# FFN layer re-pipelined across units, with a separate semaphore for the key matmul; Mamba vector-engine work moved between scan steps

A Trainium2 kernel in raw Bass, reviewed for correctness before it was run.

## The reference

~~~python
import numpy as np
import jax
import jax.numpy as jnp
def _softmax(x, axis=-1):
    return jax.nn.softmax(x, axis=axis)
def _gelu(x):
    return jax.nn.gelu(x, approximate=True)
def _silu(x):
    return jax.nn.silu(x)
def _sigmoid(x):
    return jax.nn.sigmoid(x)
def _layernorm(x, axis=-1, eps=1e-05):
    m = jnp.mean(x, axis=axis, keepdims=True)
    v = jnp.var(x, axis=axis, keepdims=True)
    return (x - m) / jnp.sqrt(v + eps)
def _scatter_add(tgt, idx, src, axis=0):
    return tgt.at[idx].add(src)
def _segment_sum(src, seg, n):
    return jax.ops.segment_sum(src, seg, n)
kernel_name = 'mk_hybrid_d1_jaxref_r8_60295c'
def setup_inputs(seed: int=0):
    np.random.seed(seed)
    _w = jnp.asarray
    def _L0_attn_a_setup():
        import jax, jax.numpy as jnp
        import numpy as np
        MODEL_DIM = 128
        NUM_HEADS = 16
        HEAD_DIM = MODEL_DIM // NUM_HEADS
        EPS = 1e-12
        CHUNK = 128
        def _pos_elu(t):
            return jax.nn.elu(t) + 1.0
        def _linear_attention(q, k, v):
            b, h, l, d = q.shape
            nc = l // CHUNK
            qc = jnp.moveaxis(q.reshape(b, h, nc, CHUNK, d), 2, 0)
            kc = jnp.moveaxis(k.reshape(b, h, nc, CHUNK, d), 2, 0)
            vc = jnp.moveaxis(v.reshape(b, h, nc, CHUNK, d), 2, 0)
            mask = jnp.tril(jnp.ones((CHUNK, CHUNK), dtype=q.dtype))
            def step(carry, inp):
                S, z = carry
                qb, kb, vb = inp
                scores = jnp.einsum('bhcd,bhsd->bhcs', qb, kb) * mask
                num = jnp.einsum('bhcd,bhde->bhce', qb, S) + jnp.einsum('bhcs,bhse->bhce', scores, vb)
                den = jnp.einsum('bhcd,bhd->bhc', qb, z) + scores.sum(-1)
                out = num / den[..., None] + EPS
                S = S + jnp.einsum('bhsd,bhse->bhde', kb, vb)
                z = z + kb.sum(axis=2)
                return ((S, z), out)
            S0 = jnp.zeros((b, h, d, d), dtype=q.dtype)
            z0 = jnp.zeros((b, h, d), dtype=q.dtype)
            _, outs = jax.lax.scan(step, (S0, z0), (qc, kc, vc))
            return jnp.moveaxis(outs, 0, 1).transpose(0, 3, 1, 2, 4).reshape(b, h * 0 + l // l, 0, 0) if False else outs
        key = jax.random.key(seed)
        kx, kq, kk, kv, ko = jax.random.split(key, 5)
        b, l = (4, 512)
        x = jax.random.normal(kx, (b, l, MODEL_DIM), dtype=jnp.float32)
        Wq = 0.02 * jax.random.normal(kq, (MODEL_DIM, MODEL_DIM), dtype=jnp.float32)
        Wk = 0.02 * jax.random.normal(kk, (MODEL_DIM, MODEL_DIM), dtype=jnp.float32)
        Wv = 0.02 * jax.random.normal(kv, (MODEL_DIM, MODEL_DIM), dtype=jnp.float32)
        Wo = 0.02 * jax.random.normal(ko, (MODEL_DIM, MODEL_DIM), dtype=jnp.float32)
        return {'x': x, 'Wq': Wq, 'Wk': Wk, 'Wv': Wv, 'Wo': Wo}
    _L0_attn_a_in = _L0_attn_a_setup()
    def _L0_attn_b_setup():
        import jax, jax.numpy as jnp
        import numpy as np
        DIM = 128
        D_STATE = 16
        D_CONV = 4
        EXPAND = 2
        D_INNER = EXPAND * DIM
        B = 4
        L = 256
        def _forward(x, W_in, conv_w, conv_b, W_xproj, W_dt, b_dt, A_log, Dp, W_out):
            Bb, Ll, _ = x.shape
            xz = x @ W_in
            xc, z = jnp.split(xz, 2, axis=-1)
            xc = jnp.transpose(xc, (0, 2, 1))
            xc = jax.lax.conv_general_dilated(xc, conv_w, window_strides=(1,), padding=((D_CONV - 1, 0),), dimension_numbers=('NCH', 'OIH', 'NCH'), feature_group_count=D_INNER)
            xc = xc + conv_b[None, :, None]
            xc = jnp.transpose(xc, (0, 2, 1))
            xc = jax.nn.silu(xc)
            B_ssm = (xc @ W_xproj)[..., D_STATE:]
            delta = jax.nn.softplus(xc @ W_dt + b_dt)
            A = -jnp.exp(A_log)
            deltaA = jnp.exp(delta[..., None] * A)
            dx = delta * xc
            def step(s, t):
                dA_t, dx_t, B_t, x_t = t
                s = dA_t * s + dx_t[:, :, None] * B_t[:, None, :]
                y = jnp.einsum('bdn,bn->bd', s, B_t) + Dp * x_t
                return (s, y)
            s0 = jnp.zeros((Bb, D_INNER, D_STATE), x.dtype)
            _, ys = jax.lax.scan(step, s0, (jnp.transpose(deltaA, (1, 0, 2, 3)), jnp.transpose(dx, (1, 0, 2)), jnp.transpose(B_ssm, (1, 0, 2)), jnp.transpose(xc, (1, 0, 2))))
            y = jnp.transpose(ys, (1, 0, 2)) * jax.nn.silu(z)
            return y @ W_out
        key = jax.random.key(seed)
        ks = jax.random.split(key, 7)
        def rn(k, shape, scale):
            return jax.random.normal(k, shape, dtype=jnp.float32) * scale
        x = jax.random.normal(ks[0], (B, L, DIM), dtype=jnp.float32)
        W_in = rn(ks[1], (DIM, 2 * D_INNER), DIM ** (-0.5))
        conv_w = rn(ks[2], (D_INNER, 1, D_CONV), D_CONV ** (-0.5))
        conv_b = jnp.zeros((D_INNER,), jnp.float32)
        W_xproj = rn(ks[3], (D_INNER, 2 * D_STATE), D_INNER ** (-0.5))
        W_dt = rn(ks[4], (D_INNER, D_INNER), D_INNER ** (-0.5))
        b_dt = jnp.zeros((D_INNER,), jnp.float32)
        A_log = jnp.log(jnp.broadcast_to(jnp.arange(1, D_STATE + 1, dtype=jnp.float32), (D_INNER, D_STATE)))
        Dp = jnp.ones((D_INNER,), jnp.float32)
        W_out = rn(ks[5], (D_INNER, DIM), D_INNER ** (-0.5))
        return dict(x=x, W_in=W_in, conv_w=conv_w, conv_b=conv_b, W_xproj=W_xproj, W_dt=W_dt, b_dt=b_dt, A_log=A_log, Dp=Dp, W_out=W_out)
    _L0_attn_b_in = _L0_attn_b_setup()
    def _L0_ffn_setup():
        import jax, jax.numpy as jnp
        import numpy as np
        DIM = 128
        def _reference_tuple_inner(x, W_r, W_k, W_v, mu_r, mu_k):
            B, T, C = x.shape
            x_prev = jnp.concatenate([jnp.zeros((B, 1, C), x.dtype), x[:, :-1, :]], axis=1)
            xr = mu_r * x + (1.0 - mu_r) * x_prev
            xk = mu_k * x + (1.0 - mu_k) * x_prev
            r = jax.nn.sigmoid(jnp.einsum('btc,dc->btd', xr, W_r))
            k = jnp.einsum('btc,dc->btd', xk, W_k)
            k_act = jnp.square(jax.nn.relu(k))
            out = r * jnp.einsum('btc,dc->btd', k_act, W_v)
            new_state = x[:, -1, :]
            return (out, new_state)
        key = jax.random.key(seed)
        ks = jax.random.split(key, 6)
        B, T, C = (8, 256, DIM)
        x = jax.random.normal(ks[0], (B, T, C), dtype=jnp.float32)
        s = 1.0 / np.sqrt(C)
        W_r = jax.random.uniform(ks[1], (C, C), jnp.float32, -s, s)
        W_k = jax.random.uniform(ks[2], (C, C), jnp.float32, -s, s)
        W_v = jax.random.uniform(ks[3], (C, C), jnp.float32, -s, s)
        mu_r = jax.random.uniform(ks[4], (C,), jnp.float32)
        mu_k = jax.random.uniform(ks[5], (C,), jnp.float32)
        return {'x': x, 'W_r': W_r, 'W_k': W_k, 'W_v': W_v, 'mu_r': mu_r, 'mu_k': mu_k}
    _L0_ffn_in = _L0_ffn_setup()
    _d = {'L0_attn_a_x': _L0_attn_a_in['x'], 'L0_attn_a_Wq': _L0_attn_a_in['Wq'], 'L0_attn_a_Wk': _L0_attn_a_in['Wk'], 'L0_attn_a_Wv': _L0_attn_a_in['Wv'], 'L0_attn_a_Wo': _L0_attn_a_in['Wo'], 'L0_attn_b_W_in': _L0_attn_b_in['W_in'], 'L0_attn_b_conv_w': _L0_attn_b_in['conv_w'], 'L0_attn_b_conv_b': _L0_attn_b_in['conv_b'], 'L0_attn_b_W_xproj': _L0_attn_b_in['W_xproj'], 'L0_attn_b_W_dt': _L0_attn_b_in['W_dt'], 'L0_attn_b_b_dt': _L0_attn_b_in['b_dt'], 'L0_attn_b_A_log': _L0_attn_b_in['A_log'], 'L0_attn_b_Dp': _L0_attn_b_in['Dp'], 'L0_attn_b_W_out': _L0_attn_b_in['W_out'], 'L0_ffn_W_r': _L0_ffn_in['W_r'], 'L0_ffn_W_k': _L0_ffn_in['W_k'], 'L0_ffn_W_v': _L0_ffn_in['W_v'], 'L0_ffn_mu_r': _L0_ffn_in['mu_r'], 'L0_ffn_mu_k': _L0_ffn_in['mu_k']}
    _x0 = _d['L0_attn_a_x']
    _d['L0_attn_a_x'] = jax.random.normal(jax.random.fold_in(jax.random.key(seed), 1), (32, 256, 128), dtype=_x0.dtype)
    del _x0
    return _d
def reference(L0_attn_a_x, L0_attn_a_Wq, L0_attn_a_Wk, L0_attn_a_Wv, L0_attn_a_Wo, L0_attn_b_W_in, L0_attn_b_conv_w, L0_attn_b_conv_b, L0_attn_b_W_xproj, L0_attn_b_W_dt, L0_attn_b_b_dt, L0_attn_b_A_log, L0_attn_b_Dp, L0_attn_b_W_out, L0_ffn_W_r, L0_ffn_W_k, L0_ffn_W_v, L0_ffn_mu_r, L0_ffn_mu_k):
    def _L0_attn_a_ref(x, Wq, Wk, Wv, Wo):
        import jax, jax.numpy as jnp
        import numpy as np
        MODEL_DIM = 128
        NUM_HEADS = 16
        HEAD_DIM = MODEL_DIM // NUM_HEADS
        EPS = 1e-12
        CHUNK = 128
        def _pos_elu(t):
            return jax.nn.elu(t) + 1.0
        def _linear_attention(q, k, v):
            b, h, l, d = q.shape
            nc = l // CHUNK
            qc = jnp.moveaxis(q.reshape(b, h, nc, CHUNK, d), 2, 0)
            kc = jnp.moveaxis(k.reshape(b, h, nc, CHUNK, d), 2, 0)
            vc = jnp.moveaxis(v.reshape(b, h, nc, CHUNK, d), 2, 0)
            mask = jnp.tril(jnp.ones((CHUNK, CHUNK), dtype=q.dtype))
            def step(carry, inp):
                S, z = carry
                qb, kb, vb = inp
                scores = jnp.einsum('bhcd,bhsd->bhcs', qb, kb) * mask
                num = jnp.einsum('bhcd,bhde->bhce', qb, S) + jnp.einsum('bhcs,bhse->bhce', scores, vb)
                den = jnp.einsum('bhcd,bhd->bhc', qb, z) + scores.sum(-1)
                out = num / den[..., None] + EPS
                S = S + jnp.einsum('bhsd,bhse->bhde', kb, vb)
                z = z + kb.sum(axis=2)
                return ((S, z), out)
            S0 = jnp.zeros((b, h, d, d), dtype=q.dtype)
            z0 = jnp.zeros((b, h, d), dtype=q.dtype)
            _, outs = jax.lax.scan(step, (S0, z0), (qc, kc, vc))
            return jnp.moveaxis(outs, 0, 1).transpose(0, 3, 1, 2, 4).reshape(b, h * 0 + l // l, 0, 0) if False else outs
        b, l, D = x.shape
        h, d = (NUM_HEADS, HEAD_DIM)
        q = (x @ Wq.T).reshape(b, l, h, d).transpose(0, 2, 1, 3)
        k = (x @ Wk.T).reshape(b, l, h, d).transpose(0, 2, 1, 3)
        v = (x @ Wv.T).reshape(b, l, h, d).transpose(0, 2, 1, 3)
        q = _pos_elu(q)
        k = _pos_elu(k)
        outs = _linear_attention(q, k, v)
        nc = l // CHUNK
        attn = outs.transpose(1, 0, 3, 2, 4).reshape(b, l, D)
        return attn @ Wo.T
    def _L0_attn_b_ref(x, W_in, conv_w, conv_b, W_xproj, W_dt, b_dt, A_log, Dp, W_out):
        import jax, jax.numpy as jnp
        import numpy as np
        DIM = 128
        D_STATE = 16
        D_CONV = 4
        EXPAND = 2
        D_INNER = EXPAND * DIM
        B = 4
        L = 256
        def _forward(x, W_in, conv_w, conv_b, W_xproj, W_dt, b_dt, A_log, Dp, W_out):
            Bb, Ll, _ = x.shape
            xz = x @ W_in
            xc, z = jnp.split(xz, 2, axis=-1)
            xc = jnp.transpose(xc, (0, 2, 1))
            xc = jax.lax.conv_general_dilated(xc, conv_w, window_strides=(1,), padding=((D_CONV - 1, 0),), dimension_numbers=('NCH', 'OIH', 'NCH'), feature_group_count=D_INNER)
            xc = xc + conv_b[None, :, None]
            xc = jnp.transpose(xc, (0, 2, 1))
            xc = jax.nn.silu(xc)
            B_ssm = (xc @ W_xproj)[..., D_STATE:]
            delta = jax.nn.softplus(xc @ W_dt + b_dt)
            A = -jnp.exp(A_log)
            deltaA = jnp.exp(delta[..., None] * A)
            dx = delta * xc
            def step(s, t):
                dA_t, dx_t, B_t, x_t = t
                s = dA_t * s + dx_t[:, :, None] * B_t[:, None, :]
                y = jnp.einsum('bdn,bn->bd', s, B_t) + Dp * x_t
                return (s, y)
            s0 = jnp.zeros((Bb, D_INNER, D_STATE), x.dtype)
            _, ys = jax.lax.scan(step, s0, (jnp.transpose(deltaA, (1, 0, 2, 3)), jnp.transpose(dx, (1, 0, 2)), jnp.transpose(B_ssm, (1, 0, 2)), jnp.transpose(xc, (1, 0, 2))))
            y = jnp.transpose(ys, (1, 0, 2)) * jax.nn.silu(z)
            return y @ W_out
        return _forward(x, W_in, conv_w, conv_b, W_xproj, W_dt, b_dt, A_log, Dp, W_out)
    def _L0_ffn_ref(x, W_r, W_k, W_v, mu_r, mu_k):
        import jax, jax.numpy as jnp
        import numpy as np
        DIM = 128
        def _reference_tuple_inner(x, W_r, W_k, W_v, mu_r, mu_k):
            B, T, C = x.shape
            x_prev = jnp.concatenate([jnp.zeros((B, 1, C), x.dtype), x[:, :-1, :]], axis=1)
            xr = mu_r * x + (1.0 - mu_r) * x_prev
            xk = mu_k * x + (1.0 - mu_k) * x_prev
            r = jax.nn.sigmoid(jnp.einsum('btc,dc->btd', xr, W_r))
            k = jnp.einsum('btc,dc->btd', xk, W_k)
            k_act = jnp.square(jax.nn.relu(k))
            out = r * jnp.einsum('btc,dc->btd', k_act, W_v)
            new_state = x[:, -1, :]
            return (out, new_state)
        return _reference_tuple_inner(x, W_r, W_k, W_v, mu_r, mu_k)[0]
    x = L0_attn_a_x
    x = x + _L0_attn_a_ref(_layernorm(x, axis=-1), L0_attn_a_Wq, L0_attn_a_Wk, L0_attn_a_Wv, L0_attn_a_Wo)
    x = x + _L0_ffn_ref(_layernorm(x, axis=-1), L0_ffn_W_r, L0_ffn_W_k, L0_ffn_W_v, L0_ffn_mu_r, L0_ffn_mu_k)
    x = x + _L0_attn_b_ref(_layernorm(x, axis=-1), L0_attn_b_W_in, L0_attn_b_conv_w, L0_attn_b_conv_b, L0_attn_b_W_xproj, L0_attn_b_W_dt, L0_attn_b_b_dt, L0_attn_b_A_log, L0_attn_b_Dp, L0_attn_b_W_out)
    x = x + _L0_ffn_ref(_layernorm(x, axis=-1), L0_ffn_W_r, L0_ffn_W_k, L0_ffn_W_v, L0_ffn_mu_r, L0_ffn_mu_k)
    return x
_drawn_inputs = setup_inputs
def setup_inputs(seed=0):
    import zlib
    import numpy as np
    out = dict(_drawn_inputs(seed))
    spreads = {'L0_attn_b_conv_b': (0.0, 0.1), 'L0_attn_b_b_dt': (0.0, 0.1), 'L0_attn_b_Dp': (1.0, 0.2)}
    factors = {'L0_attn_a_Wq': 8.0,
     'L0_attn_a_Wk': 8.0,
     'L0_attn_a_Wv': 5.022,
     'L0_attn_a_Wo': 5.077,
     'L0_ffn_mu_r': 4.016}
    for name, (base, spread) in spreads.items():
        noise = np.random.default_rng([zlib.crc32(name.encode()), seed]).standard_normal(out[name].shape)
        drawn = base * np.exp(spread * noise) if base else spread * noise
        out[name] = jnp.asarray(drawn.astype(out[name].dtype))
    for name, factor in factors.items():
        out[name] = (out[name] * factor).astype(out[name].dtype)
    return out
~~~

## The kernel before

This version passed the check below.

Parts that the change does not touch are left out, as marked.

~~~python
from contextlib import ExitStack
import concourse.bass as bass
from concourse import mybir
P = 128
SEQ = 256
NSEQ = 32
SU = 2
UC = SU * SEQ
TU = UC // P
NU = NSEQ // SU
H, HD = 16, 8
HE = HD + 1
DI = 2
NS = 16
TAPS = 4
LN_EPS, ATT_EPS = 1e-5, 1e-12
F32, BF16 = mybir.dt.float32, mybir.dt.bfloat16
ALU = mybir.AluOpType
ACT = mybir.ActivationFunctionType
AX_X = mybir.AxisListType.X
LAYERS = ("att", "ffn1", "mamba", "ffn2")
EXP_LN_SET = 6
def over_units(eng, body):
    body(0, 0, True, False)
    body(1, 1, False, False)
    with eng.Fori(0, (NU - 4) // 2) as i:
        body(i * 2 + 2, 0, False, False)
        body(i * 2 + 3, 1, False, False)
    body(NU - 2, 0, False, False)
    body(NU - 1, 1, False, True)
def from_unit(n, u):
    return not isinstance(u, int) or u >= n
def is_unit(u):
    return not isinstance(u, int) or u < NU
def after(eng, sem, count):
    if not isinstance(count, int) or count > 0:
        eng.wait_ge(sem, count)
class Memory:
    def __init__(self, nc, ctx, layer):
        self.nc, self.ctx, self.layer = nc, ctx, layer
    def sb(self, name, shape, dtype=F32):
        return self.ctx.enter_context(self.nc.sbuf_tensor(f"{self.layer}_{name}", shape, dtype))
    def ps(self, name, shape, dtype=F32):
        return self.ctx.enter_context(self.nc.psum_tensor(f"{self.layer}_{name}", shape, dtype))
    def sem(self, name):
        return self.ctx.enter_context(self.nc.semaphore(f"{self.layer}_{name}"))
def unit_cols(x_res, u, c0=0, c1=UC):
    return x_res[:, bass.ds(u, 1), c0:c1].rearrange("p o c -> p (o c)")
class Front:
    def __init__(self, nc, m, x_res, ident, neg_half, eps):
        self.nc, self.x_res, self.ident, self.neg_half, self.eps = nc, x_res, ident, neg_half, eps
        self.stats = m.sb("stats", [P, TU, 6])
        self.mean_var = m.sb("mean_var", [P, TU, 2])
        self.var_eps = m.sb("var_eps", [P, TU])
        self.rstd = m.sb("rstd", [P, TU])
        self.pad = m.sb("pad", [P, 1])
        self.xn = m.sb("xn", [P, UC])
        self.ps_t = m.ps("ps_t", [P, UC])
        self.stats_ready = m.sem("stats_ready")
        self.mean_ready = m.sem("mean_ready")
        self.eps_ready = m.sem("eps_ready")
        self.rstd_ready = m.sem("rstd_ready")
        self.xn_ready = m.sem("xn_ready")
        self.xn_transposed = m.sem("xn_transposed")
    def vector_stats(self, dve, u):
        nc = self.nc
        for j in range(TU):
            op = nc.vector.bn_stats(self.stats[:, j, :], unit_cols(self.x_res, u, j * P, (j + 1) * P))
# ... lines 69 to 73 left out
        op.then_inc(self.mean_ready, 1)
    def gpsimd_rstd(self, pool, u):
        nc = self.nc
        pool.wait_ge(self.mean_ready, u + 1)
# ... lines 78 to 80 left out
        nc.gpsimd.tensor_tensor(self.rstd[:], self.var_eps[:], self.neg_half[:],
                                ALU.pow).then_inc(self.rstd_ready, 1)
    def vector_normalise(self, dve, u, first):
        nc = self.nc
        dve.wait_ge(self.rstd_ready, u + 1)
        if not first:
            dve.wait_ge(self.xn_transposed, u)
        for j in range(TU):
            op = nc.vector.tensor_scalar(self.xn[:, j * P:(j + 1) * P],
                                         unit_cols(self.x_res, u, j * P, (j + 1) * P),
                                         self.mean_var[:, j, 0:1], self.rstd[:, j:j + 1],
                                         ALU.subtract, ALU.mult)
        op.then_inc(self.xn_ready, 1)
    def tensor_transpose(self, pe, u):
        nc = self.nc
        pe.wait_ge(self.xn_ready, u + 1)
        for j in range(TU):
            op = nc.tensor.transpose(self.ps_t[:, j * P:(j + 1) * P], self.xn[:, j * P:(j + 1) * P],
                                     self.ident[:])
        op.then_inc(self.xn_transposed, 1)
def seqs(ap):
    return ap.rearrange("p (s t) -> p s t", s=SU)
def ffn_layer(nc, layer, x_res, ident, neg_half, eps, weights, out_dram):
    wr_dram, wk_dram, wv_dram, mu_r_dram, mu_k_dram = weights
    with ExitStack() as ctx:
        m = Memory(nc, ctx, layer)
        front = Front(nc, m, x_res, ident, neg_half, eps)
        wr, wk, wv = (m.sb(n, [P, P]) for n in ("wr", "wk", "wv"))
        mu_r, mu_k = m.sb("mu_r", [P, 1]), m.sb("mu_k", [P, 1])
        xt = m.sb("xt", [P, 2, SU, SEQ + 1])
        diff = m.sb("diff", [P, 2, UC])
        xr, xk = m.sb("xr", [P, UC]), m.sb("xk", [P, UC])
        tanh_r = m.sb("tanh_r", [P, 2, UC])
        relu_k = m.sb("relu_k", [P, UC])
        k_act = m.sb("k_act", [P, 2, UC])
        gated = m.sb("gated", [P, UC])
        ps_r, ps_k, ps_v = (m.ps(n, [P, UC]) for n in ("ps_r", "ps_k", "ps_v"))
        weights_loaded = m.sem("weights_loaded")
        zero_ready = m.sem("zero_ready")
        xt_ready = m.sem("xt_ready")
        diff_ready = m.sem("diff_ready")
        mix_ready = m.sem("mix_ready")
        rk_ready = m.sem("rk_ready")
        tanh_ready = m.sem("tanh_ready")
        relu_ready = m.sem("relu_ready")
        k_act_ready = m.sem("k_act_ready")
        v_ready = m.sem("v_ready")
        gated_ready = m.sem("gated_ready")
        x_ready = m.sem("x_ready")
        stored = m.sem("stored")
        block = ctx.enter_context(nc.Block())
        @block.sync
        def _(sp):
            for dst, src in ((wr, wr_dram), (wk, wk_dram), (wv, wv_dram), (mu_r, mu_r_dram), (mu_k, mu_k_dram)):
                sp.dma_start(dst[:], src).then_inc(weights_loaded, 16)
            if out_dram is not None:
                with sp.Fori(0, NU) as u:
                    sp.wait_ge(x_ready, u + 1)
                    sp.dma_start(unit_cols(out_dram, u), unit_cols(x_res, u)).then_inc(stored, 16)
                sp.wait_ge(stored, 16 * NU)
        @block.gpsimd
        def _(pool):
            nc.gpsimd.memset(xt[:, :, :, 0:1], 0.0).then_inc(zero_ready, 1)
            pool.wait_ge(zero_ready, 1)
            front.gpsimd_rstd(pool, 0)
            def body(u, par, first, last):
                if not last:
                    front.gpsimd_rstd(pool, u + 1)
                pool.wait_ge(xt_ready, u + 1)
                nc.gpsimd.tensor_tensor(seqs(diff[:, par, :]), xt[:, par, :, 1:SEQ + 1], xt[:, par, :, 0:SEQ],
                                        ALU.subtract).then_inc(diff_ready, 1)
            over_units(pool, body)
        @block.vector
        def _(dve):
            front.vector_stats(dve, 0)
            front.vector_normalise(dve, 0, True)
            dve.wait_ge(weights_loaded, 5 * 16)
            def gate(u, par):
                dve.wait_ge(tanh_ready, u + 1)
                dve.wait_ge(v_ready, u + 1)
                nc.vector.scalar_tensor_tensor(gated[:], tanh_r[:, par, :], 1.0, ps_v[:], ALU.add,
                                               ALU.mult).then_inc(gated_ready, 1)
                dve.wait_ge(gated_ready, u + 1)
                nc.vector.scalar_tensor_tensor(unit_cols(x_res, u), gated[:], 0.5, unit_cols(x_res, u),
                                               ALU.mult, ALU.add).then_inc(x_ready, 1)
            def body(u, par, first, last):
                if not last:
                    front.vector_stats(dve, u + 1)
                if not first:
                    gate(u - 1, 1 - par)
                dve.wait_ge(diff_ready, u + 1)
                if not first:
                    dve.wait_ge(rk_ready, u)
                nc.vector.scalar_tensor_tensor(seqs(xr[:]), seqs(diff[:, par, :]), mu_r[:], xt[:, par, :, 0:SEQ],
                                               ALU.mult, ALU.add)
                nc.vector.scalar_tensor_tensor(seqs(xk[:]), seqs(diff[:, par, :]), mu_k[:], xt[:, par, :, 0:SEQ],
                                               ALU.mult, ALU.add).then_inc(mix_ready, 1)
                if not last:
                    front.vector_normalise(dve, u + 1, False)
            over_units(dve, body)
            gate(NU - 1, 1)
        @block.tensor
        def _(pe):
            front.tensor_transpose(pe, 0)
            pe.wait_ge(weights_loaded, 5 * 16)
            def gate(u, par):
                pe.wait_ge(k_act_ready, u + 1)
                for j in range(TU):
                    op = nc.tensor.matmul(ps_v[:, j * P:(j + 1) * P], k_act[:, par, j * P:(j + 1) * P], wv[:],
                                          start=True, stop=True)
                op.then_inc(v_ready, 1)
            def body(u, par, first, last):
                if not first:
                    if from_unit(2, u):
                        pe.wait_ge(gated_ready, u - 1)
                    gate(u - 1, 1 - par)
                if not first:
                    pe.wait_ge(tanh_ready, u)
                    pe.wait_ge(relu_ready, u)
                pe.wait_ge(mix_ready, u + 1)
                nc.tensor.matmul(ps_k[:], wk[:], xk[:], start=True, stop=True)
                for j in range(TU):
                    op = nc.tensor.matmul(ps_r[:, j * P:(j + 1) * P], xr[:, j * P:(j + 1) * P], wr[:],
                                          start=True, stop=True)
                op.then_inc(rk_ready, 1)
                if not last:
                    pe.wait_ge(xt_ready, u + 1)
                    front.tensor_transpose(pe, u + 1)
            over_units(pe, body)
            pe.wait_ge(gated_ready, NU - 1)
            gate(NU - 1, 1)
        @block.scalar
        def _(act):
            def copy_xt(u, par):
                act.wait_ge(front.xn_transposed, u + 1)
                if from_unit(2, u):
                    act.wait_ge(mix_ready, u - 1)
                nc.scalar.copy(xt[:, par, :, 1:SEQ + 1], seqs(front.ps_t[:])).then_inc(xt_ready, 1)
            act.wait_ge(zero_ready, 1)
            copy_xt(0, 0)
            def body(u, par, first, last):
                if not last:
                    copy_xt(u + 1, 1 - par)
                act.wait_ge(rk_ready, u + 1)
                if from_unit(2, u):
                    act.wait_ge(v_ready, u - 1)
                    act.wait_ge(gated_ready, u - 1)
                nc.scalar.activation(relu_k[:], ps_k[:], ACT.Relu).then_inc(relu_ready, 1)
                nc.scalar.activation(tanh_r[:, par, :], ps_r[:], ACT.Tanh, scale=0.5).then_inc(tanh_ready, 1)
                act.wait_ge(relu_ready, u + 1)
                nc.scalar.activation(k_act[:, par, :], relu_k[:], ACT.Square).then_inc(k_act_ready, 1)
            over_units(act, body)
def attention_layer(nc, layer, x_res, ident, neg_half, eps, d):
    TS = SEQ // P
    HB = 4
    NBK = 2
    HS = HB * NBK
    NSL = H // HS
    BC = HB * HD * HE
    D = H * HD
    with ExitStack() as ctx:
        m = Memory(nc, ctx, layer)
        front = Front(nc, m, x_res, ident, neg_half, eps)
        ps_qkv = m.ps("ps_qkv", [P, TS, 512])
        ps_sum = m.ps("ps_sum", [P, 2, NBK, 512])
        ps_o = m.ps("ps_o", [P, UC])
        w_qkv, w_o = m.sb("w_qkv", [P, 3 * D]), m.sb("w_o", [P, P])
        triangle, ones = m.sb("triangle", [P, P]), m.sb("ones", [P, P])
        att_eps = m.sb("att_eps", [P, 1])
        xt = m.sb("xt", [P, 2, UC])
        exp_qk, exp_min = m.sb("exp_qk", [P, TS, 2 * D]), m.sb("exp_min", [P, TS, 2 * D])
        qk = m.sb("qk", [P, 2, TS, 2 * D])
        v_one = m.sb("v_one", [P, 2, TS, H, HE])
        kv = m.sb("kv", [P, 2, TS, H, HD, HE])
        prod = m.sb("prod", [P, 2, H, HD, HE])
        num_den = m.sb("num_den", [P, TS, H, HE])
        inv_den = m.sb("inv_den", [P, TS, H])
        att = m.sb("att", [P, 2, TU, D])
        att_t = m.sb("att_t", [P, UC])
        x_weights_loaded = m.sem("weights_loaded")
        constants_ready = m.sem("constants_ready")
        xt_ready = m.sem("xt_ready")
        qkv_ready, v_ready, min_ready, qk_ready = (
            m.sem(n) for n in ("qkv_ready", "v_ready", "min_ready", "qk_ready"))
        kv_ready = m.sem("kv_ready")
        sum_ready, prod_ready = m.sem("sum_ready"), m.sem("prod_ready")
        reduced, inv_ready, att_ready = (
# ... lines 268 to 275 left out
        WEIGHTS = 2 * 16
        @block.gpsimd
        def _(pool):
# ... lines 279 to 285 left out
            def outer(u, s):
                pool.wait_ge(v_ready, 2 * u + s + 1)
                pool.wait_ge(qk_ready, 2 * u + s + 1)
                for t in range(TS):
                    after(pool, sum_ready, (2 * u + s - 1) * TS * NSL)
                    k = qk[:, s, t, D:2 * D].rearrange("p (h d) -> p h d", h=H).unsqueeze(3)
                    v = v_one[:, s, t].unsqueeze(2)
                    nc.gpsimd.tensor_tensor(kv[:, s, t], k.broadcast_to([P, H, HD, HE]),
                                            v.broadcast_to([P, H, HD, HE]), ALU.mult).then_inc(kv_ready, 1)
            front.gpsimd_rstd(pool, 0)
            outer(0, 0)
            def body(u, par, first, last):
                if not last:
                    front.gpsimd_rstd(pool, u + 1)
                outer(u, 1)
                if not last:
# ... lines 302 to 304 left out
        def _(dve):
            def features(u, s):
                dve.wait_ge(v_ready, 2 * u + s + 1)
                nc.vector.tensor_scalar(exp_min[:], exp_qk[:], 1.0, None, ALU.min).then_inc(min_ready, 1)
                dve.wait_ge(min_ready, 2 * u + s + 1)
                nc.vector.scalar_tensor_tensor(qk[:, s], ps_qkv[:, :, 0:2 * D], 0.0, exp_min[:], ALU.max,
                                               ALU.add).then_inc(qk_ready, 1)
            def contract(u, s):
# ... lines 313 to 326 left out
                nc.vector.reciprocal(inv_den[:], num_den[:, :, :, HD]).then_inc(inv_ready, 1)
                after(dve, att_transposed, u - 1)
                dve.wait_ge(inv_ready, 2 * u + s + 1)
            def divide(u, s, par):
# ... lines 331 to 334 left out
            def add_out(u):
                dve.wait_ge(out_ready, u + 1)
                nc.vector.tensor_tensor(unit_cols(x_res, u), ps_o[:], unit_cols(x_res, u),
                                        ALU.add).then_inc(x_ready, 1)
            front.vector_stats(dve, 0)
            front.vector_normalise(dve, 0, True)
            dve.wait_ge(constants_ready, 2)
            features(0, 0)
            def body(u, par, first, last):
                if not last:
                    front.vector_stats(dve, u + 1)
                features(u, 1)
                if not last:
                    front.vector_normalise(dve, u + 1, False)
                contract(u, 0)
                divide(u, 0, par)
                if not last:
                    features(u + 1, 0)
                if not first:
                    add_out(u - 1)
                contract(u, 1)
                divide(u, 1, par)
            over_units(dve, body)
            add_out(NU - 1)
        @block.tensor
        def _(pe):
            def project(u, s, par):
                pe.wait_ge(xt_ready, u + 1)
                after(pe, qk_ready, 2 * u + s)
                for t in range(TS):
                    j = s * TS + t
                    op = nc.tensor.matmul(ps_qkv[:, t, 0:3 * D], xt[:, par, j * P:(j + 1) * P], w_qkv[:],
                                          start=True, stop=True)
                op.then_inc(qkv_ready, 1)
            def sums(u, s):
                for t in range(TS):
                    for n in range(NSL):
                        slot = ((2 * u + s) * TS + t) * NSL + n
                        after(pe, prod_ready, slot - 1)
                        pe.wait_ge(kv_ready, (2 * u + s) * TS + t + 1)
                        for b in range(NBK):
                            h = n * HS + b * HB
                            for tt in range(t + 1):
                                op = nc.tensor.matmul(
                                    ps_sum[:, n % 2, b, 0:BC], (triangle if tt == t else ones)[:],
                                    kv[:, s, tt, h:h + HB].rearrange("p h d e -> p (h d e)"),
                                    start=tt == 0, stop=tt == t)
                        op.then_inc(sum_ready, 1)
            def transpose_att(u, par):
                pe.wait_ge(att_ready, 2 * u + 2)
                after(pe, x_ready, u)
                for j in range(TU):
                    op = nc.tensor.transpose(ps_o[:, j * P:(j + 1) * P], att[:, par, j], ident[:])
                op.then_inc(att_transposed, 1)
            def project_out(u):
                pe.wait_ge(att_t_ready, u + 1)
                for j in range(TU):
                    op = nc.tensor.matmul(ps_o[:, j * P:(j + 1) * P], att_t[:, j * P:(j + 1) * P], w_o[:],
                                          start=True, stop=True)
                op.then_inc(out_ready, 1)
            front.tensor_transpose(pe, 0)
            pe.wait_ge(x_weights_loaded, WEIGHTS)
            pe.wait_ge(constants_ready, 2)
            project(0, 0, 0)
            def body(u, par, first, last):
                project(u, 1, par)
                if not first:
                    transpose_att(u - 1, 1 - par)
                if not last:
                    pe.wait_ge(xt_ready, u + 1)
                    front.tensor_transpose(pe, u + 1)
                sums(u, 0)
                if not last:
                    project(u + 1, 0, 1 - par)
                if not first:
                    project_out(u - 1)
                sums(u, 1)
# ... lines 412 to 415 left out
        def _(act):
            def copy_xt(u, par):
                act.wait_ge(front.xn_transposed, u + 1)
                after(act, qkv_ready, 2 * u - 2)
                nc.scalar.copy(xt[:, par], front.ps_t[:]).then_inc(xt_ready, 1)
            def take_qkv(u, s):
                act.wait_ge(qkv_ready, 2 * u + s + 1)
                after(act, min_ready, 2 * u + s)
                nc.scalar.activation(exp_qk[:], ps_qkv[:, :, 0:2 * D], ACT.Exp)
                after(act, kv_ready, (2 * u + s - 1) * TS)
                nc.scalar.copy(v_one[:, s, :, :, 0:HD],
                               ps_qkv[:, :, 2 * D:3 * D].rearrange("p t (h e) -> p t h e", h=H)).then_inc(v_ready, 1)
            def copy_att(u):
                act.wait_ge(att_transposed, u + 1)
                after(act, out_ready, u)
                nc.scalar.activation(att_t[:], ps_o[:], ACT.Identity, bias=att_eps[:]).then_inc(att_t_ready, 1)
            act.wait_ge(constants_ready, 2)
            copy_xt(0, 0)
            take_qkv(0, 0)
            def body(u, par, first, last):
                take_qkv(u, 1)
                if not first:
                    copy_att(u - 1)
                if not last:
# ... lines 440 to 443 left out
def mamba_layer(nc, layer, x_res, ident, neg_half, eps, d):
    NI, NG = 16, 8
    ND, NSC, NBR, NBS = 4, 8, 2, 4
    GS = 2
    BROWS = (0, 32, 64)
    NB = BROWS[-1] + NS
    LIM_SIG = 2.0 ** 60
    LIM_EXP = 2.0 ** 43
    LN_LIM = 43 * 0.6931471805599453
    with ExitStack() as ctx:
# ... lines 454 to 494 left out
        br_ready, b_all_ready = m.sem("br_ready"), m.sem("b_all_ready")
        (xt_ready, c0_ready, c1_ready, c0_copied, c1_copied, c_exp, c_lim, c_ln, c_sig_ready, xc_ready,
         bm_ready, b_hi_ready, b_rest_ready, b_mid_ready, b_parts_ready,
         dt0_ready, dt1_ready, dt0_taken, dt1_taken, dt_lim, dt_ln, delta_ready, dx_ready,
         z0_ready, z1_ready, z0_copied, z1_copied, z_exp, z_lim, z_ln, z_sig_ready, gate_ready,
         y_taken, y_ready, out_ready, x_ready) = (m.sem(n) for n in (
             "xt_ready", "c0_ready", "c1_ready", "c0_copied", "c1_copied", "c_exp", "c_lim", "c_ln",
             "c_sig_ready", "xc_ready", "bm_ready", "b_hi_ready", "b_rest_ready", "b_mid_ready",
             "b_parts_ready", "dt0_ready", "dt1_ready", "dt0_taken", "dt1_taken", "dt_lim", "dt_ln",
# ... lines 504 to 516 left out
        WEIGHTS = 8 * 16
        @block.gpsimd
        def _(pool):
# ... lines 520 to 524 left out
            for n, row in enumerate(BROWS):
# ... lines 526 to 528 left out
                pool.wait_ge(pool_ready, n + 2)
            front.gpsimd_rstd(pool, 0)
            front.gpsimd_rstd(pool, 1)
            def take_gate(u, par):
                pool.wait_ge(z_sig_ready, u + 1)
                after(pool, y_ready, u - 1)
                nc.gpsimd.tensor_tensor(z_gate[:, par], z_in[:], z_sig[:], ALU.mult).then_inc(gate_ready, 1)
            def gate_y(u, par):
                pool.wait_ge(y_taken, u + 1)
                after(pool, out_ready, u)
                pool.wait_ge(gate_ready, u + 1)
                nc.gpsimd.tensor_tensor(y_gated[:], y_sum[:], z_gate[:, par], ALU.mult).then_inc(y_ready, 1)
            take_gate(0, 0)
            def body(u, par, first, last):
                for k in range(NI):
                    g, slot = k // 2, k % NSC
                    pool.wait_ge(b_all_ready, u * NG + g + 1)
                    pool.wait_ge(scanned, u * NI + k + 1)
                    nc.gpsimd.tensor_tensor(states[:, slot, :, :], states[:, slot, :, :], b_all[:, g % NBS, :, :],
                                            ALU.mult).then_inc(read_out, 1)
                    if k == 1 and is_unit(u + 2):
                        front.gpsimd_rstd(pool, u + 2)
                    if k == 5 and not first:
                        gate_y(u - 1, 1 - par)
                    if k == 14 and not last:
                        take_gate(u + 1, 1 - par)
            over_units(pool, body)
            gate_y(NU - 1, 1)
        @block.vector
        def _(dve):
            front.vector_stats(dve, 0)
            front.vector_normalise(dve, 0, True)
            dve.wait_ge(weights_loaded, WEIGHTS)
            nc.vector.tensor_scalar(b_dt_lim[:], b_dt[:], LN_LIM, None, ALU.subtract).then_inc(b_lim_ready, 1)
# ... lines 563 to 584 left out
            def drive(u, par, k):
                g, h, slot = k // 2, k % 2, k % NSC
                dve.wait_ge(b_all_ready, u * NG + g + 1)
                after(dve, reduced, u * NI + k - NSC + 1)
                if k == 0:
                    dve.wait_ge(dx_ready, u + 1)
# ... lines 591 to 600 left out
            def take_y(u, par):
                dve.wait_ge(reduced, (u + 1) * NI)
                after(dve, y_ready, u)
                for h in range(DI):
                    op = nc.vector.scalar_tensor_tensor(y_sum[:, h, :], xc[:, par, h, :], d_skip[:, h:h + 1],
                                                        ps_y[:, h, :], ALU.mult, ALU.add)
                op.then_inc(y_taken, 1)
            def add_out(u):
                dve.wait_ge(out_ready, u + 1)
                nc.vector.tensor_tensor(unit_cols(x_res, u), bank_b[:], unit_cols(x_res, u),
                                        ALU.add).then_inc(x_ready, 1)
            limit(c_sig, c_exp, c_lim, 0, LIM_SIG)
            take_xc(0, 0)
            take_b_rest(0, 0)
            take_b_low(0, 0)
            limit(dt_exp, dt1_taken, dt_lim, 0, LIM_EXP)
            take_delta(0, 0)
            limit(z_sig, z_exp, z_lim, 0, LIM_SIG)
            front.vector_stats(dve, 1)
            front.vector_normalise(dve, 1, False)
            drive(0, 0, 0)
            def body(u, par, first, last):
                for k in range(NI):
                    if k == 4 and not first:
                        take_y(u - 1, 1 - par)
                    if k + 1 < NI:
                        drive(u, par, k + 1)
                    elif not last:
                        drive(u + 1, 1 - par, 0)
                    scan(u, k)
                    if k == 0 and is_unit(u + 2):
                        front.vector_stats(dve, u + 2)
                    if k == 3 and not last:
                        limit(c_sig, c_exp, c_lim, u + 1, LIM_SIG)
                    if k == 5 and not last:
                        take_xc(u + 1, 1 - par)
                    if k == 8 and not last:
                        take_b_rest(u + 1, 1 - par)
                    if k == 9 and not last:
                        take_b_low(u + 1, 1 - par)
                    if k == 10 and not last:
                        limit(dt_exp, dt1_taken, dt_lim, u + 1, LIM_EXP)
                    if k == 9 and not first:
                        add_out(u - 1)
                    if k == 10 and is_unit(u + 2):
                        front.vector_normalise(dve, u + 2, False)
                    if k == 12 and not last:
                        take_delta(u + 1, 1 - par)
                    if k == 11 and not last:
                        limit(z_sig, z_exp, z_lim, u + 1, LIM_SIG)
            over_units(dve, body)
            take_y(NU - 1, 1)
            add_out(NU - 1)
        @block.tensor
        def _(pe):
            def mm(out, lhsT, rhs, start, stop):
                return nc.tensor.matmul(out, lhsT, rhs, start=start, stop=stop)
            def transpose(u):
                after(pe, dt1_taken, u)
                front.tensor_transpose(pe, u)
            def conv(u, h):
                bank, sem = ((bank_b, c0_ready), (bank_a, c1_ready))[h]
                pe.wait_ge(xt_ready, u + 1)
                if h == 0:
                    after(pe, dt0_taken, u)
                    after(pe, x_ready, u - 2)
                for t in range(TAPS):
                    op = mm(seqs(bank[:]), w_tap[:, t, h * P:(h + 1) * P], xt[:, :, t:t + SEQ],
                            t == 0, t == TAPS - 1)
                op.then_inc(sem, 1)
            def b_matrix(u, par):
                pe.wait_ge(xc_ready, u + 1)
                pe.wait_ge(z0_copied, u + 1)
                for h in range(DI):
                    op = mm(bank_a[0:NB, :], w_b[:, h, :], xc[:, par, h, :], h == 0, h == DI - 1)
                op.then_inc(bm_ready, 1)
            def dt_matrix(u, par, h):
                bank, sem = ((bank_b, dt0_ready), (bank_a, dt1_ready))[h]
                if h == 0:
                    pe.wait_ge(z1_copied, u + 1)
                else:
# ... lines 682 to 685 left out
            def z_matrix(u, h):
                bank, sem = ((bank_a, z0_ready), (bank_b, z1_ready))[h]
                pe.wait_ge((c1_copied, c0_copied)[h], u + 1)
                mm(seqs(bank[:]), w_in[:, (DI + h) * P:(DI + h + 1) * P], xt[:, :, TAPS - 1:TAPS - 1 + SEQ],
                   True, True).then_inc(sem, 1)
            def replicate(u, par, g):
                if g == 0:
                    pe.wait_ge(b_parts_ready, u + 1)
                after(pe, driven, (u * NG + g - NBR + 1) * 2)
                after(pe, b_all_ready, u * NG + g - NBR + 1)
                for j in range(GS):
                    op = mm(ps_br[:, g % NBR, j, :], select[:, g * GS + j, :], b_parts[:, par, :], True, True)
                op.then_inc(br_ready, 1)
            def reduce(u, k):
                g, h, slot = k // 2, k % 2, k % NSC
                if k == 0:
                    after(pe, y_taken, u)
                pe.wait_ge(read_out, u * NI + k + 1)
                for j in range(GS):
# ... lines 705 to 730 left out
            LAG = 4
            def body(u, par, first, last):
                for k in range(NI):
                    if k % 2 == 0:
# ... lines 735 to 738 left out
                    if k >= LAG:
                        reduce(u, k - LAG)
                    elif not first:
                        reduce(u - 1, NI - LAG + k)
                    if k == 3 and not last:
                        z_matrix(u + 1, 0)
                        z_matrix(u + 1, 1)
                    if k == 6 and not last:
                        b_matrix(u + 1, 1 - par)
                        dt_matrix(u + 1, 1 - par, 0)
                    if k == 8 and not last:
                        dt_matrix(u + 1, 1 - par, 1)
                    if k == 9 and not first:
                        project_out(u - 1, last)
                    if k == 11 and is_unit(u + 2):
                        transpose(u + 2)
                    if k == 14 and is_unit(u + 2):
                        conv(u + 2, 0)
                    if k == 15 and is_unit(u + 2):
                        conv(u + 2, 1)
            over_units(pe, body)
            for k in range(NI - LAG, NI):
                reduce(NU - 1, k)
            pe.wait_ge(x_ready, NU - 1)
            project_out(NU - 1, True)
        @block.scalar
        def _(act):
# ... lines 766 to 774 left out
            def copy_xt(u):
                act.wait_ge(front.xn_transposed, u + 1)
                after(act, z1_ready, u)
                nc.scalar.copy(xt[:, :, TAPS - 1:], seqs(bank_a[:])).then_inc(xt_ready, 1)
            def copy_c(u, h):
                bank, ready, copied = ((bank_b, c0_ready, c0_copied), (bank_a, c1_ready, c1_copied))[h]
                after(act, xc_ready, u)
                act.wait_ge(ready, u + 1)
                nc.scalar.activation(c_in[:, h, :], bank[:], ACT.Identity,
# ... lines 784 to 793 left out
            def first_b_part(u, par):
                act.wait_ge(bm_ready, u + 1)
                after(act, br_ready, (u - 1) * NG)
                nc.scalar.copy(b_parts[:, par, :], bank_a[0:NB, :]).then_inc(b_hi_ready, 1)
            def second_b_part(u, par):
# ... lines 799 to 801 left out
            def take_dt(u, h):
                bank, ready, taken = ((bank_b, dt0_ready, dt0_taken), (bank_a, dt1_ready, dt1_taken))[h]
                act.wait_ge(ready, u + 1)
                after(act, delta_ready, u)
                nc.scalar.activation(dt_exp[:, h, :], bank[:], ACT.Exp, bias=b_dt[:, h:h + 1])
                nc.scalar.activation(dt_over[:, h, :], bank[:], ACT.Relu,
                                     bias=b_dt_lim[:, h:h + 1]).then_inc(taken, 1)
            def ln_dt(u):
                act.wait_ge(dt_lim, u + 1)
                nc.scalar.activation(dt_exp[:], dt_exp[:], ACT.Ln, bias=1.0).then_inc(dt_ln, 1)
            def copy_z(u, h):
                bank, ready, copied = ((bank_a, z0_ready, z0_copied), (bank_b, z1_ready, z1_copied))[h]
                after(act, gate_ready, u)
                act.wait_ge(ready, u + 1)
                nc.scalar.copy(z_in[:, h, :], bank[:]).then_inc(copied, 1)
# ... lines 817 to 825 left out
            def exps(u, par, k):
                g, h = k // 2, k % 2
                after(act, scanned, u * NI + k - ND + 1)
                if k == 0:
                    act.wait_ge(delta_ready, u + 1)
# ... lines 831 to 835 left out
            def copy_b(u, g):
                act.wait_ge(br_ready, u * NG + g + 1)
                after(act, read_out, (u * NG + g - NBS + 1) * 2)
                nc.scalar.copy(b_all[:, g % NBS], ps_br[:, g % NBR]).then_inc(b_all_ready, 1)
            AHEAD = 3
# ... lines 841 to 858 left out
            copy_b(0, 0)
            def body(u, par, first, last):
                for k in range(NI):
                    if k + AHEAD < NI:
# ... lines 863 to 865 left out
                    if k % 2 == 0:
                        if k < NI - 2:
                            copy_b(u, k // 2 + 1)
                        elif not last:
                            copy_b(u + 1, 0)
                    if k == 12 and is_unit(u + 2):
                        copy_xt(u + 2)
                    if k == 15 and is_unit(u + 2):
# ... lines 874 to 898 left out
def load_stream(nc, x_res, x_dram):
    with nc.semaphore("x_loaded") as x_loaded, nc.Block() as block:
# ... lines 901 to 904 left out
def constants(nc, ident, neg_half, eps):
    with nc.semaphore("zeroed") as zeroed, nc.Block() as block:
# ... lines 907 to 915 left out
def hybrid_kernel(nc, d):
    with ExitStack() as ctx:
        x_res = ctx.enter_context(nc.sbuf_tensor("x_res", [P, NU, UC], F32))
        ident = ctx.enter_context(nc.sbuf_tensor("ident", [P, P], F32))
        neg_half = ctx.enter_context(nc.sbuf_tensor("neg_half", [P, TU], F32))
        eps = ctx.enter_context(nc.sbuf_tensor("eps", [P, TU], F32))
# ... lines 922 to 931 left out
def kernel(**inputs):
# ... lines 933 to 957 left out
    for name, array in arrays.items():
        array = np.ascontiguousarray(array)
        feed[f"in_{name}"] = array
        dram[name] = nc.dram_tensor(f"in_{name}", array.shape, mybir.dt.from_np(array.dtype),
                                    kind="ExternalInput").ap()
    dram["out"] = nc.dram_tensor("out_x", (P, NU, UC), F32, kind="ExternalOutput").ap()
# ... lines 964 to 967 left out
~~~

## The change

The FFN layers should overlap units more deeply. LayerNorm statistics run two units ahead, normalisation and transpose lead each body, and the token-shift difference is taken one unit early. A new semaphore `k_ready` lets ScalarE start Relu and Square while TensorE still computes the receptance matmuls. In the Mamba layer, three vector-engine steps move to other scan steps so that the next transpose is fed earlier and the output addition waits less. The helper `from_unit` goes away in favour of `after`.

~~~diff
--- before.py
+++ after.py
@@ -27,10 +27,8 @@
         body(i * 2 + 2, 0, False, False)
         body(i * 2 + 3, 1, False, False)
     body(NU - 2, 0, False, False)
     body(NU - 1, 1, False, True)
-def from_unit(n, u):
-    return not isinstance(u, int) or u >= n
 def is_unit(u):
     return not isinstance(u, int) or u < NU
 def after(eng, sem, count):
     if not isinstance(count, int) or count > 0:
@@ -119,8 +117,9 @@
         zero_ready = m.sem("zero_ready")
         xt_ready = m.sem("xt_ready")
         diff_ready = m.sem("diff_ready")
         mix_ready = m.sem("mix_ready")
+        k_ready = m.sem("k_ready")
         rk_ready = m.sem("rk_ready")
         tanh_ready = m.sem("tanh_ready")
         relu_ready = m.sem("relu_ready")
         k_act_ready = m.sem("k_act_ready")
@@ -141,15 +140,20 @@
         @block.gpsimd
         def _(pool):
             nc.gpsimd.memset(xt[:, :, :, 0:1], 0.0).then_inc(zero_ready, 1)
             pool.wait_ge(zero_ready, 1)
-            front.gpsimd_rstd(pool, 0)
-            def body(u, par, first, last):
-                if not last:
-                    front.gpsimd_rstd(pool, u + 1)
+            def difference(u, par):
                 pool.wait_ge(xt_ready, u + 1)
                 nc.gpsimd.tensor_tensor(seqs(diff[:, par, :]), xt[:, par, :, 1:SEQ + 1], xt[:, par, :, 0:SEQ],
                                         ALU.subtract).then_inc(diff_ready, 1)
+            front.gpsimd_rstd(pool, 0)
+            difference(0, 0)
+            front.gpsimd_rstd(pool, 1)
+            def body(u, par, first, last):
+                if not last:
+                    difference(u + 1, 1 - par)
+                if is_unit(u + 2):
+                    front.gpsimd_rstd(pool, u + 2)
             over_units(pool, body)
         @block.vector
         def _(dve):
             front.vector_stats(dve, 0)
@@ -162,22 +166,22 @@
                                                ALU.mult).then_inc(gated_ready, 1)
                 dve.wait_ge(gated_ready, u + 1)
                 nc.vector.scalar_tensor_tensor(unit_cols(x_res, u), gated[:], 0.5, unit_cols(x_res, u),
                                                ALU.mult, ALU.add).then_inc(x_ready, 1)
-            def body(u, par, first, last):
-                if not last:
-                    front.vector_stats(dve, u + 1)
-                if not first:
-                    gate(u - 1, 1 - par)
+            front.vector_stats(dve, 1)
+            def body(u, par, first, last):
+                if not last:
+                    front.vector_normalise(dve, u + 1, False)
                 dve.wait_ge(diff_ready, u + 1)
-                if not first:
-                    dve.wait_ge(rk_ready, u)
+                after(dve, rk_ready, u)
                 nc.vector.scalar_tensor_tensor(seqs(xr[:]), seqs(diff[:, par, :]), mu_r[:], xt[:, par, :, 0:SEQ],
                                                ALU.mult, ALU.add)
                 nc.vector.scalar_tensor_tensor(seqs(xk[:]), seqs(diff[:, par, :]), mu_k[:], xt[:, par, :, 0:SEQ],
                                                ALU.mult, ALU.add).then_inc(mix_ready, 1)
-                if not last:
-                    front.vector_normalise(dve, u + 1, False)
+                if not first:
+                    gate(u - 1, 1 - par)
+                if is_unit(u + 2):
+                    front.vector_stats(dve, u + 2)
             over_units(dve, body)
             gate(NU - 1, 1)
         @block.tensor
         def _(pe):
@@ -189,47 +193,44 @@
                     op = nc.tensor.matmul(ps_v[:, j * P:(j + 1) * P], k_act[:, par, j * P:(j + 1) * P], wv[:],
                                           start=True, stop=True)
                 op.then_inc(v_ready, 1)
             def body(u, par, first, last):
+                if not last:
+                    pe.wait_ge(xt_ready, u + 1)
+                    front.tensor_transpose(pe, u + 1)
                 if not first:
-                    if from_unit(2, u):
-                        pe.wait_ge(gated_ready, u - 1)
+                    after(pe, gated_ready, u - 1)
                     gate(u - 1, 1 - par)
-                if not first:
-                    pe.wait_ge(tanh_ready, u)
-                    pe.wait_ge(relu_ready, u)
+                after(pe, tanh_ready, u)
+                after(pe, relu_ready, u)
                 pe.wait_ge(mix_ready, u + 1)
-                nc.tensor.matmul(ps_k[:], wk[:], xk[:], start=True, stop=True)
+                nc.tensor.matmul(ps_k[:], wk[:], xk[:], start=True, stop=True).then_inc(k_ready, 1)
                 for j in range(TU):
                     op = nc.tensor.matmul(ps_r[:, j * P:(j + 1) * P], xr[:, j * P:(j + 1) * P], wr[:],
                                           start=True, stop=True)
                 op.then_inc(rk_ready, 1)
-                if not last:
-                    pe.wait_ge(xt_ready, u + 1)
-                    front.tensor_transpose(pe, u + 1)
             over_units(pe, body)
             pe.wait_ge(gated_ready, NU - 1)
             gate(NU - 1, 1)
         @block.scalar
         def _(act):
             def copy_xt(u, par):
                 act.wait_ge(front.xn_transposed, u + 1)
-                if from_unit(2, u):
-                    act.wait_ge(mix_ready, u - 1)
+                after(act, mix_ready, u - 1)
                 nc.scalar.copy(xt[:, par, :, 1:SEQ + 1], seqs(front.ps_t[:])).then_inc(xt_ready, 1)
             act.wait_ge(zero_ready, 1)
             copy_xt(0, 0)
             def body(u, par, first, last):
                 if not last:
                     copy_xt(u + 1, 1 - par)
+                act.wait_ge(k_ready, u + 1)
+                nc.scalar.activation(relu_k[:], ps_k[:], ACT.Relu).then_inc(relu_ready, 1)
+                act.wait_ge(relu_ready, u + 1)
+                after(act, v_ready, u - 1)
+                nc.scalar.activation(k_act[:, par, :], relu_k[:], ACT.Square).then_inc(k_act_ready, 1)
                 act.wait_ge(rk_ready, u + 1)
-                if from_unit(2, u):
-                    act.wait_ge(v_ready, u - 1)
-                    act.wait_ge(gated_ready, u - 1)
-                nc.scalar.activation(relu_k[:], ps_k[:], ACT.Relu).then_inc(relu_ready, 1)
+                after(act, gated_ready, u - 1)
                 nc.scalar.activation(tanh_r[:, par, :], ps_r[:], ACT.Tanh, scale=0.5).then_inc(tanh_ready, 1)
-                act.wait_ge(relu_ready, u + 1)
-                nc.scalar.activation(k_act[:, par, :], relu_k[:], ACT.Square).then_inc(k_act_ready, 1)
             over_units(act, body)
 def attention_layer(nc, layer, x_res, ident, neg_half, eps, d):
     TS = SEQ // P
     HB = 4
@@ -635,15 +636,15 @@
                     if k == 5 and not last:
                         take_xc(u + 1, 1 - par)
                     if k == 8 and not last:
                         take_b_rest(u + 1, 1 - par)
-                    if k == 9 and not last:
+                    if k == 10 and not last:
                         take_b_low(u + 1, 1 - par)
                     if k == 10 and not last:
                         limit(dt_exp, dt1_taken, dt_lim, u + 1, LIM_EXP)
-                    if k == 9 and not first:
+                    if k == 12 and not first:
                         add_out(u - 1)
-                    if k == 10 and is_unit(u + 2):
+                    if k == 9 and is_unit(u + 2):
                         front.vector_normalise(dve, u + 2, False)
                     if k == 12 and not last:
                         take_delta(u + 1, 1 - par)
                     if k == 11 and not last:
~~~

## The check

The check is the build for the chip, then a run in the instruction-level simulator with its race detector on. The run must end, and the outputs must be finite and agree with the reference within bounds. The ways it can end:

A. it passes
B. a data race: two accesses to the same memory (SBUF, PSUM or DRAM) that nothing orders, a PSUM bank conflict among them
C. a semaphore race: a wait that different increments can meet, or an increment or clear that is not ordered with a wait and can change what the wait sees
D. deadlock or hang: instructions wait on each other for ever, whether the build finds the cycle, the simulator stops, or the run times out
E. NaN or inf turns up in an output or on the way
F. wrong values: finite, but they differ from the reference by more than the check allows
G. a read of memory that was never written or still holds another tile's data, or an access out of bounds
H. the build refuses the kernel: no space, an operand or instruction that the hardware rules do not allow, or a check of the builder such as low-precision accumulation
I. the chip stops the program with an error

## The review, before the run

**FFN LayerNorm front.** VectorE now runs stats(0), norm(0), stats(1). Body u then runs norm(u+1), mix(u), gate(u-1), stats(u+2).
- `mean_var` has one buffer. stats(u+2) follows norm(u+1) on the same queue, and norm(u+1) waited on `rstd_ready`, so GpSimd's read is finished.
- `rstd` has one buffer. GpSimd's rstd(u+2) waits for `mean_ready` u+3, which comes from stats(u+2), queued after norm(u+1). The old code ordered it the same way.
- `xn`: norm(u+1) waits for `xn_transposed` ≥ u+1, so transpose(u) is done.
- `ps_t`: PE waits for `xt_ready` u+1 before transpose(u+1).

**xt and diff, two buffers each.** copy_xt(u+1) uses `after(act, mix_ready, u - 1)` with its own u, so mix(u-1) has finished. mix(u-1) itself waited for `diff_ready`, so both readers of that xt half are done. difference(u+1) waits for `xt_ready` u+2, which carries the same guarantee for `diff`.

**xr, xk, ps_k, ps_r.** `after(dve, rk_ready, u)` protects xr and xk. The key matmul precedes the rk matmuls on PE, so `rk_ready` covers it. `k_ready` rises once per unit and ACT waits for u+1. PE reuses the two banks after `tanh_ready` u and `relu_ready` u. Each tensor is [128, 512] fp32, a full 2 KiB bank, so Relu on ps_k does not share a bank with the ps_r writes.

**k_act, tanh_r, ps_v, relu_k.**
- Square(u) waits for `v_ready` u-1, so gate(u-2) has read that k_act half.
- Tanh(u) waits for `gated_ready` u-1, which covers the DVE read of the same tanh_r half.
- PE's gate(u-1) waits for `gated_ready` u-1 before rewriting ps_v.
- Relu to Square still waits on `relu_ready`. Rewriting relu_k after the previous Square is same-queue order, as before.

**FFN deadlock trace.**
- Prelude: mean 1, rstd 1, xn 1, transposed 1, xt 1, diff 1; stats(1) then gives mean 2 and rstd 2.
- Body 0: norm(1) and transpose(1) run; mix 0 gives `mix_ready` 1; k and rk reach 1; stats(2) gives mean 3.
- Body 1: norm(2), transpose(2); PE gate(0) needs `k_act_ready` 1, already given. DVE gate(0) follows mix 1 and needs tanh 1 and v 1, neither of which needs anything later on DVE.
- Body 2: PE gate(1) needs `gated_ready` 1 from DVE body 1.
- The pattern repeats with no cycle.
- Ends: NU is 16 and the loop covers u = 2 to 13. `is_unit(u + 2)` is false at 14 and 15, so rstd and stats each run 16 times. difference also runs 16 times. The final gates need `gated_ready` 15, which DVE's body 15 gives.

**Mamba reorder.**
- add_out(u-1) moves from step 9 to 12. bank_b is next written by conv(u+2, 0) at PE step 14, which waits for `x_ready` u. DVE at step 12 needs drive(13), hence b_all group 6 and reduce(5), which PE issues at step 9. Nothing before add_out needs that conv.
- norm(u+2) moves from 10 to 9. It needs rstd(u+2), issued at GpSimd step 1, and transpose(u+1) from the previous body. The earlier `xn_ready` cannot overwrite bank_a early, because transpose still has `after(pe, dt1_taken, u)`.
- take_b_low moves from 9 to 10, still ahead of limit(dt) in source order. Its consumer, replicate(u+1) group 0, comes near PE step 14. If dt_matrix half 1 at PE step 8 waits on it, DVE must still reach step 10. drive(11) needs group 5, the same group as drive(10), and reduce(3) from PE step 7. So that wait would still be met.

**Numerics, shapes, space.** No arithmetic or operand changes, and one extra semaphore is small against the 256 on the core, of which some are reserved. Relu, Square and Tanh are only reordered.

**Least trust.** The Mamba moves, because the waits inside take_b_low, dt_matrix and project_out are not shown. A use of the deleted `from_unit` in an omitted line would also fail at build, but all visible code outside the FFN uses `after`.

A 92%, B 3%, C 0.5%, D 2.5%, E 0.3%, F 0.7%, G 0.3%, H 0.6%, I 0.1%

Forecast: A

## The result

The version failed with a data race.

~~~text
RaceCondition: Single-core race (core 0)
WRITE(ffn1_gated) without proper synchronization with prior op READ(ffn1_gated) which is DVE instruction #810, but this WRITE is only synchronized with DVE instructions through #809.
Prior Instruction I-1722 : DVE TensorScalarPtr wait:S[ffn1_gated_ready]>=14 out=[dt.float32@x_res_set+6656:[[8192, 128], [1, 512]]] in=[dt.float32@ffn1_gated_set:[[512, 128], [1, 512]], 0.5, dt.float32@x_res_set+6656:[[8192, 128], [1, 512]]] op0=AluOpType.mult reverse0=False op1=AluOpType.add reverse1=False apply_transpose=False is_tensor_scalar_addr=False is_scalar_tensor_tensor=True is_tensor_tensor_scan=False negate_second_output=False  update:S[ffn1_x_ready]++1
Current Instruction I-1729 : DVE TensorScalarPtr wait:S[ffn1_v_ready]>=15 out=[dt.float32@ffn1_gated_set:[[512, 128], [1, 512]]] in=[dt.float32@ffn1_tanh_r_set:[[1024, 128], [1, 512]], 1, dt.float32@ffn1_ps_v_set:[[512, 128], [1, 512]]] op0=AluOpType.add reverse0=False op1=AluOpType.mult reverse1=False apply_transpose=False is_tensor_scalar_addr=False is_scalar_tensor_tensor=True is_tensor_tensor_scan=False negate_second_output=False  update:S[ffn1_gated_ready]++1
Prior Instruction Traceback:
  File
~~~

## The repair

A later version passed the same check. Against the failing version:

~~~diff
--- before.py
+++ after.py
@@ -156,18 +156,19 @@
             over_units(pool, body)
         @block.vector
         def _(dve):
             front.vector_stats(dve, 0)
             front.vector_normalise(dve, 0, True)
             dve.wait_ge(weights_loaded, 5 * 16)
             def gate(u, par):
                 dve.wait_ge(tanh_ready, u + 1)
                 dve.wait_ge(v_ready, u + 1)
+                after(dve, x_ready, u)
                 nc.vector.scalar_tensor_tensor(gated[:], tanh_r[:, par, :], 1.0, ps_v[:], ALU.add,
                                                ALU.mult).then_inc(gated_ready, 1)
                 dve.wait_ge(gated_ready, u + 1)
                 nc.vector.scalar_tensor_tensor(unit_cols(x_res, u), gated[:], 0.5, unit_cols(x_res, u),
                                                ALU.mult, ALU.add).then_inc(x_ready, 1)
             front.vector_stats(dve, 1)
             def body(u, par, first, last):
                 if not last:
                     front.vector_normalise(dve, u + 1, False)
~~~

## Why

**The fault.** `gated` has one buffer. In `gate(u)` a first instruction writes it, and a second reads it to update `x_res` and raises `x_ready`. The next gate's write must come after that read. Both run on VectorE, and the message shows that their queue order does not count as ordering them. No wait in `gate` names `x_ready`, so the order has to come through some other wait.

**Before the change** it came through the mix. The body ran gate(u-1), then mix(u). The next gate, gate(u), waits for `tanh_ready` u+1. That needs the receptance matmuls of unit u, which wait for `mix_ready` u+1. The mix follows the read in gate(u-1) on VectorE, so the read was covered on every trip.

**After the change** mix(u) stands before `gate(u - 1, 1 - par)`. The read in gate(u-2) now comes after mix(u-1), in body u-1, so the tanh chain stops short of it. Another chain covers most trips:
- Body u-1 ends with `front.vector_stats(dve, u + 2)`, which there is stats(u+1). It follows the read and raises `mean_ready` to u+2.
- GpSimd's rstd(u+1) waits for that count.
- norm(u+1), at the head of body u, waits for `rstd_ready` u+2.

This chain needs unit u+1 to exist. In body 15 it does not:
- Body 14 has no stats, because `is_unit(u + 2)` asks for 16 < 16.
- Body 15 has no normalise, because `last` is true.

**The waits left before gate(14) writes, in body 15:**
- `diff_ready` 16 leads back to norm(15), early in body 14.
- `rk_ready` 15 and `tanh_ready` 15 lead back to mix(14), also before gate(13).
- `v_ready` 15 leads to TensorE's wait for `gated_ready` 14, which is the write in gate(13).

The write in gate(13) is the newest VectorE instruction covered. Its read comes next and is not covered.

**The message agrees.** The prior instruction waits for `ffn1_gated_ready` >= 14 and addresses `x_res_set+6656`. Since 6656 = 13 × 512, it is the read in gate(13). The current one waits for `ffn1_v_ready` >= 15, so it is the write in gate(14). "Only synchronized with DVE instructions through #809", with the read at #810, fits the write in gate(13) as #809.

By the same count gate(15), called after `over_units`, lacks the edge to the read in gate(14). The run stopped before it, so this was not run.

**The repair.** `after(dve, x_ready, u)` holds the write in gate(u) until `x_ready` is u, the increment raised by the read in gate(u-1). It covers every gate after gate(0) directly, 14 and 15 among them. The increment comes from an earlier VectorE instruction, so the wait adds no cycle. This is a real order, not a silenced check. On gates 1 to 13 it repeats an order the statistics chain already gave.

**Not involved.** `k_ready`, the Relu/Square/Tanh reorder, the early difference and the Mamba step moves all stay as they were in the version that passes. Moving the gate behind the mix removed the old cover, and the statistics chain that took its place ends before the last two gates.

**Not settled.** The log does not show whether the checker would also have reported gate(15).

## On a chip

Nothing shown settles this. The Trainium skill, "VectorE: DVE Perf Modes", reports stale reads between two consecutive VectorE instructions where the later one reads what the earlier one wrote, with no semaphore between them; here a later write follows an earlier read, with two mix instructions between them at the reported place and none before gate(15). Damage on silicon is therefore unproven, though the code did not enforce the order.

## The review in hindsight

The forecast of A was wrong. The paragraph headed "k_act, tanh_r, ps_v, relu_k" goes through the gate's inputs but never lists `gated`, a buffer both of whose accesses are on VectorE and whose neighbours had just been reordered.

For the sister case it wrote "Rewriting relu_k after the previous Square is same-queue order, as before." That took queue order as enough without checking. `relu_k` is safe for another reason: TensorE waits for `k_act_ready` before the next key matmul raises `k_ready`. The line `dve.wait_ge(gated_ready, u + 1)`, a VectorE wait on VectorE's own write, showed that for the read after that write this code does not rely on queue order.

The review also had the decisive fact: "`is_unit(u + 2)` is false at 14 and 15". It used this to count increments, and did not ask which orders those statistics had carried. Asking what proves the read in gate(13) finished before gate(14) writes would have led back to mix(14), now ahead of that read, and to stats(16), which does not exist.

Its counts for the other buffers and its deadlock trace agree with the repaired version passing.

## What to carry to other kernels

When steps on one engine are reordered, list every single-buffered tile that only that engine touches, and name the semaphore chain from each read to the next write. A chain may be incidental, running through another step that happened to sit in between, and moving that step removes it. Repeat the trace for the last trips, where guards such as `if not last` and `is_unit(u + 2)` drop the steps that carried the order. A direct wait on the reader's own semaphore, as `after(dve, x_ready, u)` gives, does not depend on neighbouring steps.
